# A change to a kernel

A Trainium2 kernel in Tile. Each change is traced through the code before it is run; then its result is given, and at the end why.

## The inputs

The reference program's inputs, by name, type and shape:

~~~text
L0_attn_a_x: float32 [2, 2048, 256]
L0_attn_a_gamma: float32 [256]
L0_attn_a_w_qkva: float32 [768, 256]
L0_attn_b_W_q: float32 [256, 1024]
L0_attn_b_W_k: float32 [256, 1024]
L0_attn_b_W_v: float32 [256, 1024]
L0_attn_b_W_o: float32 [1024, 256]
L0_ffn_W1: float32 [1024, 256]
L0_ffn_b1: float32 [1024]
L0_ffn_W2: float32 [256, 1024]
L0_ffn_b2: float32 [256]
~~~

## The kernel

This version passes the check below.

~~~python
from contextlib import ExitStack
import concourse.bass as bass
import concourse.tile as tile
from concourse import mybir
from concourse.masks import make_identity, make_upper_triangular
from concourse._compat import with_exitstack
FP = mybir.dt.float32
AF = mybir.ActivationFunctionType
ALU = mybir.AluOpType
AX = mybir.AxisListType
P = 128
B, T, D = 2, 2048, 256
ND = D // P
FF = 4 * D
NF = FF // P
H, DK = 16, 64
NPR = H * DK // P
NCH = B * T // P
CPB = T // P
BC = 4
BT = BC * P
NBLK = T // BT
CH = 64
SQ = 32
NQ = P // SQ
HF, HB, HD, HK = NF // 2, BT // 2, D // 2, H * DK // 2
LN_EPS = 1e-5
RMS_EPS = 1e-12
@with_exitstack
def kernel_body(
    ctx: ExitStack,
    tc: tile.TileContext,
    x: bass.AP,
    gamma: bass.AP,
    wqkva_t: bass.AP,
    w_q: bass.AP,
    w_k: bass.AP,
    w_v: bass.AP,
    w_o: bass.AP,
    w1_t: bass.AP,
    b1: bass.AP,
    w2_t: bass.AP,
    b2: bass.AP,
    out: bass.AP,
):
    nc = tc.nc
    xf = x.rearrange("b t d -> (b t) d")
    of = out.rearrange("b t d -> (b t) d")
    const = ctx.enter_context(tc.tile_pool(name="const", bufs=1))
    psum_pool = ctx.enter_context(tc.tile_pool(name="psum", bufs=1, space=bass.MemoryType.PSUM))
    rings = {"ps": list(range(8))}
    def bank(shape, name, tag="ps"):
        ring = rings[tag]
        ring.append(ring.pop(0))
        return psum_pool.tile(shape, FP, tag=f"bank{ring[-1]}", bufs=1, name=name)
    def three_rings():
        order = rings["ps"]
        rings.update(ps=order[:4], uT=order[4:6], oT=order[6:])
    x_sb = const.tile([P, NCH, D], FP, name="x_sb")
    b1_sb = const.tile([P, NF], FP, name="b1_sb")
    b2_sb = const.tile([P, D], FP, name="b2_sb")
    wq = const.tile([P, ND, H * DK], FP, tag="wq", name="wq")
    wk = const.tile([P, ND, H * DK], FP, tag="wk", name="wk")
    wv = const.tile([P, ND, H * DK], FP, tag="wv", name="wv")
    wo = const.tile([P, NPR, D], FP, name="wo")
    ident = const.tile([P, P], FP, name="ident")
    mask2 = const.tile([P, CH], FP, name="mask2")
    mhalf = const.tile([P, BC], FP, name="mhalf")
    wq_t = const.tile([P, 3, HK], FP, tag="wq_t", name="wq_t")
    wk_t = const.tile([P, 3, HK], FP, tag="wk_t", name="wk_t")
    wv_t = const.tile([P, 3, HK], FP, tag="wv_t", name="wv_t")
    norm_pool = ctx.enter_context(tc.tile_pool(name="norm", bufs=2))
    front_ctx = ctx.enter_context(ExitStack())
    early = front_ctx.enter_context(tc.tile_pool(name="early", bufs=1))
    wqkva = early.tile([P, ND, 3 * D], FP, name="wqkva")
    gam = early.tile([P, ND], FP, name="gam")
    w1 = early.tile([P, ND, FF], FP, name="w1")
    w2 = early.tile([P, NF, D], FP, name="w2")
    w1_s = early.tile([P, 3, HF * P], FP, name="w1_s")
    w2_t3 = early.tile([P, 3, HF, HD], FP, name="w2_t3")
    dram = ctx.enter_context(tc.tile_pool(name="dram", bufs=1, space=bass.MemoryType.DRAM))
    blocks = [b * CPB + k * BC for k in range(NBLK) for b in range(B)]
    def rows(ap, g0, n):
        return ap[g0 * P : (g0 + n) * P, :].rearrange("(c p) d -> p c d", p=P)
    for c in range(BC):
        g = blocks[0] + c
        (nc.scalar if c % 2 else nc.sync).dma_start(out=x_sb[:, g, :], in_=xf[g * P : (g + 1) * P, :])
    nc.scalar.dma_start(out=gam, in_=gamma)
    for part in (2, 1, 0):
        cols = slice(part * D, (part + 1) * D)
        nc.sync.dma_start(out=wqkva[:, :, cols], in_=wqkva_t[:, cols].rearrange("(c p) e -> p c e", p=P))
    nc.sync.dma_start(out=x_sb[:, blocks[1] : blocks[1] + BC, :], in_=rows(xf, blocks[1], BC))
    for c in range(ND):
        nc.sync.dma_start(out=w1[:, c, :], in_=w1_t[c * P : (c + 1) * P, :])
    nc.sync.dma_start(out=x_sb[:, blocks[2] : blocks[2] + BC, :], in_=rows(xf, blocks[2], BC))
    nc.sync.dma_start(out=w2, in_=w2_t.rearrange("(c p) e -> p c e", p=P))
    for g0 in blocks[3:]:
        nc.sync.dma_start(out=x_sb[:, g0 : g0 + BC, :], in_=rows(xf, g0, BC))
    for w_sb, w_in in ((wk, w_k), (wq, w_q), (wv, w_v), (wo, w_o)):
        nc.sync.dma_start(out=w_sb, in_=w_in.rearrange("(c p) e -> p c e", p=P))
    make_identity(nc, ident)
    mask = early.tile([P, P], FP, name="mask")
    make_upper_triangular(nc, mask, val=1.0, diag=False)
    nc.gpsimd.affine_select(
        out=mask, in_=mask, compare_op=ALU.not_equal, fill=1.0, base=0,
        pattern=[[-1, P]], channel_multiplier=1,
    )
    for c in range(2):
        r = slice(c * CH, (c + 1) * CH)
        nc.gpsimd.tensor_copy(mask2[r, :], mask[r, r])
    ones = early.tile([P, P], FP, name="ones")
    nc.vector.memset(ones, 1.0)
    nc.gpsimd.memset(mhalf, -0.5)
    nc.gpsimd.dma_start(out=b1_sb, in_=b1)
    nc.gpsimd.dma_start(out=b2_sb, in_=b2.partition_broadcast(P))
    def chunks(g0, n=BC):
        return list(range(g0, g0 + n))
    def norm_stats(pool, cs, rms=False, bias=False, between=None):
        n, g0 = len(cs), cs[0]
        st = pool.tile([P, BC, 6], FP, tag="st", name=f"st{g0}")
        mv = pool.tile([P, BC, 2], FP, tag="mv", name=f"mv{g0}")
        rs = pool.tile([P, BC], FP, tag="rs", name=f"rs{g0}")
        for c, g in enumerate(cs):
            nc.vector.bn_stats(st[:, c, :], x_sb[:, g, :])
            nc.vector.bn_aggr(mv[:, c, :], st[:, c, :])
            if between and c == n // 2 - 1:
                between()
        mean, var = mv[:, :n, 0], mv[:, :n, 1]
        r = rs[:, :n]
        if rms:
            nc.vector.tensor_scalar(r, var, LN_EPS, RMS_EPS * RMS_EPS / D, ALU.add, ALU.mult)
            nc.vector.tensor_tensor(r, r, var, ALU.max)
        else:
            nc.gpsimd.tensor_scalar_add(r, var, LN_EPS)
        nc.gpsimd.tensor_tensor(r, r, mhalf[:, :n], ALU.pow)
        nb = None
        if bias:
            nb = pool.tile([P, BC], FP, tag="nb", name=f"nb{g0}")
            nc.gpsimd.tensor_tensor(nb[:, :n], mean, r, ALU.mult)
            nc.gpsimd.tensor_scalar_mul(nb[:, :n], nb[:, :n], -1.0)
        return mv, rs, nb
    def norm_rows(pool, cs, stats, xn=None, **kw):
        mv, rs, nb = stats
        if xn is None:
            xn = pool.tile([P, len(cs), D], FP, tag="xn", name=f"xn{cs[0]}", **kw)
        for c, g in enumerate(cs):
            if nb is None:
                nc.vector.tensor_scalar(
                    xn[:, c, :], x_sb[:, g, :], mv[:, c, 0:1], rs[:, c : c + 1],
                    ALU.subtract, ALU.mult,
                )
            else:
                nc.scalar.activation(
                    xn[:, c, :], x_sb[:, g, :], AF.Identity,
                    bias=nb[:, c : c + 1], scale=rs[:, c : c + 1],
                )
        return xn
    def norm_turned(pool, cs, xn, rms=False, xnT=None, **kw):
        n, g0 = len(cs), cs[0]
        if xnT is None:
            xnT = pool.tile([P, ND, n * P], FP, tag="xnT", name=f"xnT{g0}", **kw)
        if not rms and ND * n * P <= 512:
            pt = bank([P, ND, n * P], f"pt{g0}")
            for d in range(ND):
                for c in range(n):
                    nc.tensor.transpose(
                        pt[:, d, c * P : (c + 1) * P], xn[:, c, d * P : (d + 1) * P], ident
                    )
            nc.scalar.copy(xnT, pt)
            return xnT
        xn = xn if isinstance(xn, list) else [xn]
        m = n // len(xn)
        for d in range(ND):
            pt = bank([P, n * P], f"pt{g0}_{d}")
            for c in range(n):
                nc.tensor.transpose(
                    pt[:, c * P : (c + 1) * P], xn[c // m][:, c % m, d * P : (d + 1) * P], ident
                )
            if rms:
                nc.scalar.activation(xnT[:, d, :], pt, AF.Copy, scale=gam[:, d : d + 1])
            else:
                nc.scalar.copy(xnT[:, d, :], pt)
        return xnT
    def ternary_sum(pool, w, name, on_vector):
        wf = w.rearrange("p c e -> p (c e)")
        n = wf.shape[1] // D
        part = pool.tile([P, n], FP, tag="part", name=f"part_{name}")
        if on_vector:
            nc.vector.tensor_reduce(
                part, wf.rearrange("p (a e) -> p a e", e=D), AX.X, ALU.add, apply_absolute_value=True
            )
            return part
        for k in range(n):
            size = pool.tile([P, D], FP, tag="abs", name=f"abs_{name}{k}")
            nc.scalar.activation(size, wf[:, k * D : (k + 1) * D], AF.Abs, accum_out=part[:, k : k + 1])
        return part
    def ternary_total(pool, part, name):
        tot = pool.tile([P, 1], FP, tag="tot", name=f"tot_{name}")
        nc.vector.tensor_reduce(tot, part, AX.X, ALU.add)
        return tot
    def ternary_scale(pool, w, tot, name):
        n = w.shape[1] * w.shape[2]
        pm = bank([P, 1], f"pm_{name}")
        nc.tensor.matmul(pm, lhsT=ones, rhs=tot, start=True, stop=True)
        hs = pool.tile([P, 1], FP, tag="hs", name=f"hs_{name}")
        nc.vector.tensor_scalar(hs, pm, 1.0 / (P * n), 1e-8, ALU.mult, ALU.max)
        nc.vector.tensor_scalar_mul(hs, hs, 0.5)
        nhs = pool.tile([P, 1], FP, tag="nhs", name=f"nhs_{name}")
        nc.vector.tensor_scalar_mul(nhs, hs, -1.0)
        return hs, nhs
    def ternary_part(pool, w, scale, part, name):
        hs, nhs = scale
        n = w.shape[1] * w.shape[2] // 4
        wf = w.rearrange("p c e -> p (c e)")[:, part * n : (part + 1) * n]
        t = pool.tile([P, n], FP, tag="t", name=f"t_{name}{part}")
        nc.vector.scalar_tensor_tensor(t, wf, hs, wf, ALU.is_gt, ALU.subtract)
        nc.vector.scalar_tensor_tensor(t, wf, nhs, t, ALU.is_lt, ALU.subtract)
        nc.gpsimd.tensor_tensor(wf, wf, t, ALU.subtract)
    def scan_part(pool, g0, n, xnT, e, last, between=None):
        nt = n * P
        ps = []
        for part in (2, 1, 0):
            pq = bank([P, BT], f"pq{g0}_{e}_{part}")
            col = part * D + e * P
            for d in range(ND):
                nc.tensor.matmul(
                    pq[:, :nt], lhsT=wqkva[:, d, col : col + P], rhs=xnT[:, d, :],
                    start=(d == 0), stop=(d == ND - 1),
                )
            ps.append(pq[:, :nt])
            if part == 2 and between:
                between()
        pa, pkv, pq = ps
        a = pool.tile([P, BT], FP, tag="a", name=f"a{g0}_{e}")
        nc.scalar.activation(a[:, :nt], pa, AF.Sigmoid)
        sc = pool.tile([P, BT], FP, tag="sc", name=f"sc{g0}_{e}")
        nc.vector.tensor_tensor_scan(sc[:, :nt], a[:, :nt], pkv, last.get(e, 0.0), ALU.mult, ALU.add)
        end = pool.tile([P, 1], FP, tag="end", bufs=6, name=f"end{g0}_{e}")
        nc.gpsimd.tensor_copy(end, sc[:, nt - 1 : nt])
        last[e] = end
        y = pool.tile([P, BT], FP, tag="y", name=f"y{g0}_{e}")
        nc.vector.tensor_tensor(y[:, :nt], sc[:, :nt], pq, ALU.mult)
        return y
    def scan_add(g0, n, ys):
        for e, y in enumerate(ys):
            py = bank([P, BC, P], f"py{g0}_{e}")
            for c in range(n):
                nc.tensor.transpose(py[:, c, :], y[:, c * P : (c + 1) * P], ident)
            xs = x_sb[:, g0 : g0 + n, e * P : (e + 1) * P]
            nc.vector.tensor_tensor(xs, xs, py[:, :n, :], ALU.add)
    def ffn_weights_in():
        lo, hi = slice(0, HF * P), slice(HF * P, FF)
        A11, A12, A21, A22 = w1[:, 0, lo], w1[:, 1, lo], w1[:, 0, hi], w1[:, 1, hi]
        S1, S2, S3, S4 = w1_s[:, 0, :], w1_s[:, 1, :], A21, w1_s[:, 2, :]
        nc.gpsimd.tensor_tensor(S1, A21, A22, ALU.add)
        nc.gpsimd.tensor_tensor(S2, S1, A11, ALU.subtract)
        nc.gpsimd.tensor_tensor(S3, A11, A21, ALU.subtract)
        nc.gpsimd.tensor_tensor(S4, A12, S2, ALU.subtract)
    def ffn_weights_out(first):
        lo, hi = slice(0, HF), slice(HF, NF)
        l, r = slice(0, HD), slice(HD, D)
        B11, B12, B21, B22 = w2[:, lo, l], w2[:, lo, r], w2[:, hi, l], w2[:, hi, r]
        T1, T2, T3, T4 = w2_t3[:, 0], w2_t3[:, 1], B12, w2_t3[:, 2]
        if first:
            nc.gpsimd.tensor_tensor(T1, B12, B11, ALU.subtract)
        else:
            nc.gpsimd.tensor_tensor(T2, B22, T1, ALU.subtract)
            nc.gpsimd.tensor_tensor(T3, B22, B12, ALU.subtract)
            nc.gpsimd.tensor_tensor(T4, B21, T2, ALU.subtract)
    kept = {}
    def ffn_weights_away():
        for nm, w in (("w1", w1), ("w1_s", w1_s), ("w2", w2), ("w2_t3", w2_t3)):
            kept[nm] = dram.tile(w.shape, FP, tag=f"d{nm}", name=f"d{nm}")
            nc.sync.dma_start(out=kept[nm], in_=w)
    def ffn_weights_back(nm, tag):
        w = const.tile(kept[nm].shape, FP, tag=tag, name=f"{nm}_back")
        nc.scalar.dma_start(out=w, in_=kept[nm])
        return w
    def weights_kv(w, t):
        l, r = slice(0, HK), slice(HK, H * DK)
        B11, B12, B21, B22 = w[:, 0, l], w[:, 0, r], w[:, 1, l], w[:, 1, r]
        T1, T2, T3, T4 = t[:, 0, :], t[:, 1, :], B12, t[:, 2, :]
        nc.gpsimd.tensor_tensor(T1, B12, B11, ALU.subtract)
        nc.gpsimd.tensor_tensor(T2, B22, T1, ALU.subtract)
        nc.gpsimd.tensor_tensor(T3, B22, B12, ALU.subtract)
        nc.gpsimd.tensor_tensor(T4, B21, T2, ALU.subtract)
    def ffn_rows(pool, g0, xnT, ts=None):
        if ts is None:
            t = pool.tile([P, 4, HB], FP, tag="xT", bufs=1, name=f"xT{g0}")
            ts = [t[:, i, :] for i in range(4)]
        l, r = slice(0, HB), slice(HB, BT)
        B11, B12, B21, B22 = xnT[:, 0, l], xnT[:, 0, r], xnT[:, 1, l], xnT[:, 1, r]
        T1, T2, T3, T4 = ts
        nc.gpsimd.tensor_tensor(T1, B12, B11, ALU.subtract)
        nc.gpsimd.tensor_tensor(T2, B22, T1, ALU.subtract)
        nc.gpsimd.tensor_tensor(T3, B22, B12, ALU.subtract)
        nc.gpsimd.tensor_tensor(T4, B21, T2, ALU.subtract)
        return xnT, ts
    def ffn_in(g0, rhs, hT, tags=("ps", "ps", "ps"), apart=False):
        xnT, (T1, T2, T3, T4) = rhs
        l, r = slice(0, HB), slice(HB, BT)
        lo, hi = slice(0, HF * P), slice(HF * P, FF)
        A11, A12, S3, A22 = w1[:, 0, lo], w1[:, 1, lo], w1[:, 0, hi], w1[:, 1, hi]
        S1, S2, S4 = w1_s[:, 0, :], w1_s[:, 1, :], w1_s[:, 2, :]
        B11, B21, B22 = xnT[:, 0, l], xnT[:, 1, l], xnT[:, 1, r]
        X, Y, Z = {}, {}, {}
        def product(at, a, name, tag, A, Bm):
            new = a not in at
            if new:
                at[a] = bank([P, 2, HB], f"h{name}{g0}_{a}", tag)
            for j in range(2):
                f = 2 * a + j
                nc.tensor.matmul(
                    at[a][:, j, :], lhsT=A[:, f * P : (f + 1) * P], rhs=Bm,
                    start=(new and j == 0), stop=True, skip_group_check=True,
                )
        def C(i, k, a):
            return hT[a + (2 if i == 2 else 0)][:, :, l if k == 1 else r]
        def gelu(i, k, a, src=None):
            for j in range(2):
                f = 2 * a + j + (HF if i == 2 else 0)
                out = C(i, k, a)[:, j, :]
                nc.scalar.activation(
                    out, out if src is None else src[:, j, :], AF.Gelu, bias=b1_sb[:, f : f + 1]
                )
        def p1(a):
            product(X, a, "x", tags[0], A11, B11)
            nc.scalar.copy(C(1, 1, a), X[a])
            if apart:
                nc.vector.tensor_tensor(C(1, 1, a), C(1, 1, a), Y[a], ALU.add)
        def p2(a):
            product(Y, a, "y", tags[1], A12, B21)
            if apart:
                return
            nc.vector.tensor_tensor(C(1, 1, a), C(1, 1, a), Y[a], ALU.add)
            if a == 1:
                gelu(1, 1, 0)
        def p6(a):
            product(X, a, "x", tags[0], S2, T2)
            nc.scalar.copy(C(1, 2, a), X[a])
            if apart:
                gelu(1, 1, a)
            elif a == 0:
                gelu(1, 1, 1)
        def p5(a):
            product(Z, a, "z", tags[2], S1, T1)
            nc.vector.tensor_copy(C(2, 2, a), Z[a])
        def p7(a):
            product(X, a, "x", tags[0], S3, T3)
            nc.vector.tensor_tensor(C(2, 2, a), C(2, 2, a), X[a], ALU.add)
            gelu(2, 2, a)
        def p3(a):
            product(Z, a, "z", tags[2], S4, B22)
            nc.vector.tensor_tensor(C(1, 2, a), C(1, 2, a), Z[a], ALU.add)
            if a == 1 or apart:
                gelu(1, 2, a)
        def p4(a):
            product(X, a, "x", tags[0], A22, T4)
            if a == 0 and not apart:
                gelu(1, 2, a)
            gelu(2, 1, a, X[a])
        if apart:
            order = [(p, a) for a in range(2) for p in (p2, p1, p5, p6, p7, p3, p4)]
        else:
            order = (
                (p1, 0), (p2, 0), (p1, 1), (p2, 1), (p6, 0), (p5, 0), (p6, 1), (p7, 0), (p5, 1), (p7, 1),
                (p3, 0), (p4, 0), (p3, 1), (p4, 1),
            )
        for p, a in order:
            p(a)
            yield
    def ffn_out(sums, g0, hT, store=False, tags=("ps", "ps", "ps")):
        l, r = slice(0, HB), slice(HB, BT)
        A11, A12 = [h[:, :, l] for h in hT[:2]], [h[:, :, l] for h in hT[2:]]
        A21, A22 = [h[:, :, r] for h in hT[:2]], [h[:, :, r] for h in hT[2:]]
        cl, cr = slice(0, HD), slice(HD, D)
        lo, hi = slice(0, HF), slice(HF, NF)
        B11, B21, B22, T3 = w2[:, lo, cl], w2[:, hi, cl], w2[:, hi, cr], w2[:, lo, cr]
        T1, T2, T4 = (w2_t3[:, i] for i in range(3))
        banks = {}
        def combine(out, a, b, op):
            for h in range(2):
                nc.vector.tensor_tensor(out[h], a[h], b[h], op)
        def product(name, tag, A, Bm, i, k):
            new = name not in banks
            if new:
                banks[name] = bank([P, 2, HD], f"o{name}{g0}", tag)
            for c in range(2):
                for f in range(HF):
                    nc.tensor.matmul(
                        banks[name][:, c, :], lhsT=A[f // 2][:, f % 2, c * P : (c + 1) * P], rhs=Bm[:, f, :],
                        start=(new and c == 0 and f == 0), stop=(f == HF - 1), skip_group_check=True,
                    )
            g = g0 + 2 * (i - 1)
            xs = x_sb[:, g : g + 2, cl if k == 1 else cr]
            nc.vector.tensor_tensor(xs, xs, banks[name], ALU.add)
        def room():
            t = next(sums)
            return [t[:, :2, :], t[:, 2:, :]]
        S1, S2 = room(), room()
        combine(S1, A21, A22, ALU.add)
        combine(S2, S1, A11, ALU.subtract)
        yield
        product("x", tags[0], A11, B11, 1, 1)
        S3, S4 = room(), room()
        combine(S3, A11, A21, ALU.subtract)
        combine(S4, A12, S2, ALU.subtract)
        yield
        product("z", tags[2], S1, T1, 2, 2)
        yield
        product("x", tags[0], S2, T2, 1, 2)
        yield
        product("y", tags[1], A12, B21, 1, 1)
        yield
        product("x", tags[0], S3, T3, 2, 2)
        yield
        product("z", tags[2], S4, B22, 1, 2)
        if store:
            nc.sync.dma_start(out=rows(of, g0, 2), in_=x_sb[:, g0 : g0 + 2, :])
        yield
        product("x", tags[0], A22, T4, 2, 1)
        if store:
            nc.sync.dma_start(out=rows(of, g0 + 2, 2), in_=x_sb[:, g0 + 2 : g0 + 4, :])
    def hidden_sums(pool, g0):
        t = pool.tile([P, 4, HF, HB], FP, tag="hS", bufs=1, name=f"hS{g0}")
        return (t[:, i] for i in range(4))
    def ffn_bias(g0):
        xs = x_sb[:, g0 : g0 + BC, :]
        nc.gpsimd.tensor_tensor(xs, xs, b2_sb.unsqueeze(1).to_broadcast([P, BC, D]), ALU.add)
    def hidden(pool, g0):
        t = pool.tile([P, NF, BT], FP, tag="hT", bufs=1, name=f"hT{g0}")
        return [t[:, 2 * i : 2 * i + 2, :] for i in range(NF // 2)]
    def run(steps, n=None):
        for _ in steps if n is None else zip(range(n), steps):
            pass
    def front(scan_pool, ffn_pool, tern_pool, then, later):
        last = [{} for _ in range(B)]
        units = [(blocks[0], 2), (blocks[0] + 2, 2)] + [(g0, BC) for g0 in blocks[1:]]
        st, xn, xnT, ys, fst, fn = {}, {}, {}, {}, {}, {}
        def s_(u, bias=True, between=None):
            g0, n = units[u]
            st[u] = norm_stats(scan_pool, chunks(g0, n), rms=True, bias=bias, between=between)
        def r_(u):
            xn[u] = norm_rows(scan_pool, chunks(*units[u]), st.pop(u))
        def t_(u):
            xnT[u] = norm_turned(scan_pool, chunks(*units[u]), xn.pop(u), rms=True)
        def q_(u, e, between=None):
            g0, n = units[u]
            ys.setdefault(u, []).append(scan_part(scan_pool, g0, n, xnT[u], e, last[g0 // CPB], between))
        def a_(u):
            scan_add(*units[u], ys.pop(u))
        def fs_(i):
            fst[i] = norm_stats(ffn_pool, chunks(blocks[i]), bias=True)
        def fr_(i):
            fn[i] = norm_rows(ffn_pool, chunks(blocks[i]), fst.pop(i), bufs=1)
        def ft_(i):
            fn[i] = norm_turned(ffn_pool, chunks(blocks[i]), fn[i], bufs=1)
        def fw_(i):
            fn[i] = ffn_rows(ffn_pool, blocks[i], fn[i])
        def tern(w, scale, part):
            ternary_part(tern_pool, w, scale, part, "w1" if w is w1 else "w2")
        scales = {}
        def quarters_1():
            scales[1] = ternary_scale(tern_pool, w1, tot1, "w1")
            tern(w1, scales[1], 0)
            tern(w1, scales[1], 1)
        def quarters_2():
            scales[2] = ternary_scale(tern_pool, w2, tot2, "w2")
            tern(w2, scales[2], 0)
        s_(0, bias=False)
        r_(0)
        s_(1, bias=False)
        r_(1)
        t_(0)
        q_(0, 0)
        s_(2)
        t_(1)
        q_(0, 1)
        tot1 = ternary_total(tern_pool, ternary_sum(tern_pool, w1, "w1", True), "w1")
        r_(2)
        q_(1, 0)
        s_(3)
        a_(0)
        t_(2)
        q_(1, 1)
        r_(3)
        q_(2, 0, quarters_1)
        sum2 = ternary_sum(tern_pool, w2, "w2", False)
        s_(4)
        a_(1)
        tern(w1, scales[1], 2)
        t_(3)
        q_(2, 1)
        r_(4)
        tern(w1, scales[1], 3)
        ffn_weights_in()
        tot2 = ternary_total(tern_pool, sum2, "w2")
        q_(3, 0)
        fs_(0)
        a_(2)
        t_(4)
        q_(3, 1, quarters_2)
        fr_(0)
        tern(w2, scales[2], 1)
        q_(4, 0)
        fs_(1)
        a_(3)
        tern(w2, scales[2], 2)
        ft_(0)
        q_(4, 1)
        fw_(0)
        tern(w2, scales[2], 3)
        for i in range(len(blocks)):
            u = i + 4
            g0 = blocks[i]
            hT = hidden(ffn_pool, g0)
            if i > 2 and i - 3 < len(later):
                later[i - 3]()
            if i == 2:
                ffn_weights_away()
            steps = ffn_in(g0, fn.pop(i), hT)
            run(steps, 4)
            if i == 0:
                ffn_weights_out(True)
                ffn_weights_out(False)
            elif i + 1 == len(blocks):
                then[0]()
            def middle():
                run(steps, 3)
                if u < len(units):
                    a_(u)
            def outputs():
                run(steps, 2)
                if i + 1 < len(blocks):
                    fr_(i + 1)
                else:
                    then[1]()
                if i > 0 and u + 1 < len(units):
                    r_(u + 1)
                run(steps, 2)
            def rest():
                nonlocal steps
                middle()
                run(steps)
                steps = ffn_out(hidden_sums(ffn_pool, g0), g0, hT)
                outputs()
            if i == 0:
                s_(5, between=rest)
            else:
                rest()
            run(steps, 1)
            if i + 1 < len(blocks):
                ft_(i + 1)
                fw_(i + 1)
                ffn_bias(blocks[i + 1])
                if i == 0:
                    r_(5)
                elif i == 1:
                    ffn_bias(blocks[0])
            else:
                then[2]()
            run(steps, 2)
            if u + 1 < len(units):
                t_(u + 1)
            run(steps)
            if u + 1 < len(units):
                q_(u + 1, 0)
            if i + 2 < len(blocks):
                fs_(i + 2)
            if u + 2 < len(units):
                s_(u + 2)
            if u + 1 < len(units):
                q_(u + 1, 1)
    def attention(keep, pool, state, last):
        halves = [slice(0, CH), slice(CH, P)]
        def feats(h, p):
            return slice(p * P + h * DK, p * P + (h + 1) * DK)
        steps = [(b, n) for n in range(CPB) for b in range(B)]
        d = [dict() for _ in steps]
        before = {}
        act, dve = nc.scalar.copy, nc.vector.tensor_copy
        def pair_sums(n):
            x = pairs[n]
            S = pool.tile([P, 4, P], FP, tag="S", bufs=1, name=f"S{n}")
            l, r = slice(0, P), slice(P, 2 * P)
            x11, x12, x21, x22 = x[:, 0, l], x[:, 1, l], x[:, 0, r], x[:, 1, r]
            for o, a, b_, op in (
                (S[:, 0, :], x21, x22, ALU.add), (S[:, 1, :], S[:, 0, :], x11, ALU.subtract),
                (S[:, 2, :], x11, x21, ALU.subtract), (S[:, 3, :], x12, S[:, 1, :], ALU.subtract),
            ):
                nc.gpsimd.tensor_tensor(o, a, b_, op)
            pairs[n] = x, S
        class Seven:
            def __init__(self, n, nm, tag):
                x, S = pairs[n]
                self.n, self.nm, self.tag = n, nm, tag
                l, r = slice(0, P), slice(P, 2 * P)
                lo, hi = slice(0, HK), slice(HK, 2 * HK)
                w, c = {"qT": (wq, wq_t), "kN": (wk, wk_t), "vN": (wv, wv_t)}[nm]
                self.A = {
                    1: x[:, 0, l], 2: x[:, 1, l], 4: x[:, 1, r],
                    3: S[:, 3, :], 5: S[:, 0, :], 6: S[:, 1, :], 7: S[:, 2, :],
                }
                self.B = {
                    1: w[:, 0, lo], 7: w[:, 0, hi], 2: w[:, 1, lo], 3: w[:, 1, hi],
                    4: c[:, 2, :], 5: c[:, 0, :], 6: c[:, 1, :],
                }
            def take(self):
                shape = [P, NPR, P] if self.nm == "qT" else [P, H * DK]
                bufs = 3 if self.nm == "kN" else 4
                o = [keep.tile(shape, FP, tag=self.nm, bufs=bufs, name=f"{self.nm}{b}_{self.n}") for b in range(B)]
                for b in range(B):
                    d[B * self.n + b][self.nm] = o[b]
                if self.nm == "qT":
                    lo, hi = slice(0, NPR // 2), slice(NPR // 2, NPR)
                    self.C = {11: o[0][:, lo, :], 12: o[0][:, hi, :], 21: o[1][:, lo, :], 22: o[1][:, hi, :]}
                else:
                    lo, hi = slice(0, HK), slice(HK, 2 * HK)
                    self.C = {11: o[0][:, lo], 12: o[0][:, hi], 21: o[1][:, lo], 22: o[1][:, hi]}
            def product(self, at, i, tag=None):
                new = tag is not None
                shape = [P, NPR // 2, P] if self.nm == "qT" else [P, HK]
                if new:
                    setattr(self, at, bank(shape, f"h{self.nm}{self.n}_{at}", tag))
                to = getattr(self, at)
                if self.nm == "qT":
                    for j in range(NPR // 2):
                        nc.tensor.matmul(
                            to[:, j, :], lhsT=self.B[i][:, j * P : (j + 1) * P], rhs=self.A[i],
                            start=(new and j == 0), stop=True, skip_group_check=True,
                        )
                else:
                    nc.tensor.matmul(
                        to, lhsT=self.A[i], rhs=self.B[i], start=new, stop=True, skip_group_check=True
                    )
            def add(self, c, at):
                nc.vector.tensor_tensor(self.C[c], self.C[c], getattr(self, at), ALU.add)
            def go(self, *which):
                for i in which:
                    if i == 2:
                        self.product("Y", 2, "ps")
                    elif i == 1:
                        self.take()
                        self.product("X", 1, self.tag)
                        act(self.C[11], self.X)
                    elif i == 0:
                        self.add(11, "Y")
                    elif i == 5:
                        self.product("Z", 5, self.tag)
                        act(self.C[22], self.Z)
                    elif i == 6:
                        self.product("X", 6)
                        act(self.C[12], self.X)
                    elif i == 7:
                        self.product("X", 7)
                        self.add(22, "X")
                    elif i == 3:
                        self.product("Z", 3)
                        self.add(12, "Z")
                    elif i == 4:
                        self.product("X", 4)
                        act(self.C[21], self.X)
        def turned(src, s, nm, tag):
            b, n = steps[s]
            t = pool.tile([P, NPR, P], FP, tag=tag, bufs=2, name=f"{nm}{b}_{n}")
            for g in range(2):
                pt = bank([P, 4, P], f"h{nm}{b}_{n}_{g}")
                for j in range(4):
                    nc.tensor.transpose(pt[:, j, :], src(4 * g + j), ident)
                nc.vector.tensor_copy(t[:, 4 * g : 4 * g + 4, :], pt)
            d[s][nm] = t
        mask8 = mask2.unsqueeze(1).to_broadcast([P, NPR, CH])
        def products(s, left, nm):
            b, n = steps[s]
            banks = [bank([P, NPR, CH], f"h{nm}{b}_{n}_{h}") for h in range(2)]
            for p in range(NPR):
                for c in range(2):
                    for h in range(2):
                        nc.tensor.matmul(
                            banks[h][halves[c], p, :], lhsT=d[s][left][halves[h], p, halves[c]],
                            rhs=d[s]["qT"][halves[h], p, halves[c]], start=True, stop=True,
                        )
            d[s][nm] = pool.tile([P, 2, NPR, CH], FP, tag=nm, bufs=1, name=f"{nm}{b}_{n}")
            for h in range(2):
                nc.vector.tensor_tensor(d[s][nm][:, h], banks[h], mask8, ALU.mult)
        def inter(s, sums, nm):
            b, n = steps[s]
            banks = [bank([P, NPR, CH], f"h{nm}{b}_{n}_{c}", nm) for c in range(2)]
            for p in range(NPR):
                for c in range(2):
                    if d[s][sums][c] is None:
                        continue
                    for h in range(2):
                        nc.tensor.matmul(
                            banks[c][halves[h ^ c], p, :], lhsT=d[s][sums][c][halves[h], p, :],
                            rhs=d[s]["qT"][halves[h], p, halves[c]],
                            start=(p == 0), stop=False, skip_group_check=True,
                        )
            d[s][nm + "b"] = banks
        def intra(s, sums, nat, pm, nm):
            b, n = steps[s]
            banks = d[s][nm + "b"]
            for p in range(NPR):
                for c in range(2):
                    for h in range(2):
                        nc.tensor.matmul(
                            banks[c][halves[h ^ c], p, :], lhsT=d[s][nat][halves[c], feats(h, p)],
                            rhs=d[s][pm][halves[c], h, p, :],
                            start=(d[s][sums][c] is None and p == 0), stop=True,
                            skip_group_check=True,
                        )
        def evict(s, nm, copy=act):
            b, n = steps[s]
            banks = d[s][nm + "b"]
            t = pool.tile([P, NPR, P], FP, tag=nm, bufs=2 if nm == "uT" else 1, name=f"{nm}{b}_{n}")
            copy(t[:, :, halves[0]], banks[0])
            for h in range(2):
                copy(t[halves[h], :, halves[1]], banks[1][halves[h ^ 1], :, :])
            d[s][nm] = t
        def update(s, left, right, sums):
            b, n = steps[s]
            prev = before.get((b, sums))
            last = n == CPB - 1
            banks = [bank([P, NPR, DK], f"h{sums}{b}_{n}_{c}") for c in range(1 if last else 2)]
            for p in range(NPR):
                for c in range(len(banks)):
                    for h in range(2):
                        nc.tensor.matmul(
                            banks[c][halves[h], p, :], lhsT=d[s][left][halves[c], feats(h, p)],
                            rhs=d[s][right][halves[c], feats(h, p)], start=True, stop=True,
                        )
            d[s][sums] = [prev]
            for c in range(len(banks)):
                t = state.tile([P, NPR, DK], FP, tag=f"{sums}{b}", bufs=3, name=f"{sums}{b}_{n}_{c}")
                if prev is None:
                    nc.vector.tensor_copy(t, banks[c])
                else:
                    nc.vector.tensor_tensor(t, prev, banks[c], ALU.add)
                d[s][sums].append(t)
                prev = t
            before[b, sums] = prev
        def outward(s, half):
            b, n = steps[s]
            if half == 0:
                d[s]["y"] = bank([P, D], f"hy{b}_{n}")
            py = d[s]["y"]
            for p in range(half * NPR // 2, (half + 1) * NPR // 2):
                nc.tensor.matmul(
                    py, lhsT=d[s]["oT"][:, p, :], rhs=wo[:, p, :],
                    start=(p == 0), stop=(p == NPR - 1),
                )
            if half == 1:
                xs = x_sb[:, b * CPB + n, :]
                nc.vector.tensor_tensor(xs, xs, py, ALU.add)
                d[s].clear()
        def turn_squares(s, nm, src):
            b, n = steps[s]
            sq = pool.tile([P, NQ, SQ, NPR], FP, tag="sq", bufs=2, name=f"s{nm}{b}_{n}")
            nc.vector.transpose(sq.rearrange("p b j q -> p b q j"), src)
            dr = dram.tile([NQ, SQ, NQ, SQ * NPR], FP, tag=f"d{nm}", bufs=3, name=f"d{nm}{b}_{n}")
            nc.sync.dma_start(out=dr.rearrange("a i b c -> (a i) b c"), in_=sq.rearrange("p b j q -> p b (j q)"))
            d[s]["d" + nm] = dr
        def turn_rows(s, nm):
            b, n = steps[s]
            raw = pool.tile([P, P, NPR], FP, tag="raw", bufs=2, name=f"r{nm}{b}_{n}")
            for b_ in range(NQ):
                nc.sync.dma_start(
                    out=raw[b_ * SQ : (b_ + 1) * SQ].rearrange("i (a j) q -> i a (j q)", a=NQ),
                    in_=d[s]["d" + nm][:, :, b_, :].rearrange("a i c -> i a c"),
                )
            d[s]["r" + nm] = raw
        def turn_end(s, nm):
            b, n = steps[s]
            t = pool.tile([P, NPR, P], FP, tag=nm, bufs=1, name=f"{nm}{b}_{n}")
            act(t, d[s]["r" + nm].rearrange("p t q -> p q t"))
            d[s][nm] = t
        def keys_out(s):
            turn_squares(s, "kT", d[s]["kN"].rearrange("t (q b i) -> t b q i", q=NPR, b=NQ))
        def units_out(s):
            turn_squares(s, "uN", d[s]["uT"].rearrange("f q (b i) -> f b q i", b=NQ))
        def units_end(s):
            turn_end(s, "uN")
            d[s]["uN"] = d[s]["uN"].rearrange("p a e -> p (a e)")
        def units(s):
            uT = d[s]["uT"]
            turned(lambda p: uT[:, p, :], s, "uN", "raw")
            d[s]["uN"] = d[s]["uN"].rearrange("p a e -> p (a e)")
        NS = len(steps)
        pair_sums(0)
        stats = norm_stats(norm_pool, pair(1), bias=True)
        k, q = Seven(0, "kN", "uT"), Seven(0, "qT", "oT")
        k.go(2, 1)
        q.go(2, 1)
        k.go(0, 5, 6)
        q.go(0, 5, 6)
        xn = norm_rows(norm_pool, pair(1), stats)
        k.go(7, 3)
        keys_out(0)
        turn_rows(0, "kT")
        q.go(7)
        k.go(4)
        q.go(3, 4)
        v = Seven(0, "vN", "oT")
        v.go(2, 1)
        v.go(0, 5, 6)
        update(0, "kN", "kN", "S")
        v.go(7, 3)
        keys_out(1)
        turn_end(0, "kT")
        for s in range(NS):
            first, n = s % 2 == 0, s // 2
            more = n + 1 < CPB
            inter(s, "S", "uT")
            products(s, "kT", "p1")
            if first and n + 2 < CPB:
                stats = norm_stats(norm_pool, pair(n + 2), bias=True)
            elif s == NS - 4:
                last.stats()
            elif s == NS - 2:
                last.second_stats()
            if s == 0:
                v.go(4)
                pairs[1] = norm_turned(norm_pool, pair(1), xn, bufs=1)
                pair_sums(1)
            if s % 2 == 1 and more:
                q, v = Seven(n + 1, "qT", "uT"), Seven(n + 1, "vN", "oT")
            if s == 1:
                q.go(2)
                v.go(2)
                keys_out(s + 1)
            elif s % 2 == 1 and s + 1 < NS:
                keys_out(s + 1)
            if s == 2:
                k = Seven(n + 1, "kN", "uT")
                k.go(2)
            if first and s > 0:
                units_end(s - 1)
            if s >= 3:
                outward(s - 3, 1)
            intra(s, "S", "kN", "p1", "uT")
            if s >= 2:
                intra(s - 2, "M", "vN", "p2", "oT")
            if s + 1 < NS:
                turn_rows(s + 1, "kT")
            evict(s, "uT")
            if not more:
                if s >= 2:
                    evict(s - 2, "oT")
                last.begin(first)
                fill = last.fill
                fill(2)
                if not first:
                    units_end(s - 1)
                    units(s)
                fill(2)
            elif first:
                if s != 2:
                    k = Seven(n + 1, "kN", "uT")
                    k.go(2)
                k.go(1)
                if s >= 2:
                    evict(s - 2, "oT")
                k.go(0, 5)
            else:
                if s >= 2:
                    evict(s - 2, "oT", dve)
                units_end(s - 1)
                units_out(s)
                turn_rows(s, "uN")
                if s > 1:
                    q.go(2)
                    v.go(2)
                q.go(1)
                v.go(1)
                q.go(0, 5)
                v.go(0, 5)
                q.go(6)
                v.go(6)
            if s == NS - 4:
                last.rows()
            elif s == NS - 1:
                last.second_rows()
            if s + 1 < NS:
                update(s + 1, "kN", "kN", "S")
            if s >= 1:
                update(s - 1, "uN", "vN", "M")
            if s == NS - 1:
                update(s, "uN", "vN", "M")
            elif first:
                units_out(s)
            if not more:
                fill(2)
            elif first:
                k.go(6, 3, 7)
            else:
                v.go(7)
                q.go(7)
                v.go(3, 4)
                q.go(3)
            if s + 1 < NS:
                turn_end(s + 1, "kT")
            if s >= 1:
                inter(s - 1, "M", "oT")
                products(s - 1, "uT", "p2")
            if not more:
                fill(1)
            elif first:
                k.go(4)
                if n + 2 < CPB:
                    xn = norm_rows(norm_pool, pair(n + 2), stats)
            else:
                q.go(4)
            if not first and s + 2 < NS:
                keys_out(s + 2)
            if first:
                turn_rows(s, "uN")
            if not first and n + 2 < CPB:
                pairs[n + 2] = norm_turned(norm_pool, pair(n + 2), xn, bufs=1)
                pair_sums(n + 2)
            elif s == NS - 3:
                last.turned()
            if s == NS - 4:
                last.weights("w1")
            elif s == NS - 3:
                last.weights("w2")
            if s >= 2:
                outward(s - 2, 0)
        last.out()
        outward(NS - 3, 1)
        intra(NS - 2, "M", "vN", "p2", "oT")
        evict(NS - 2, "oT")
        last.out()
        inter(NS - 1, "M", "oT")
        products(NS - 1, "uT", "p2")
        outward(NS - 2, 0)
        outward(NS - 2, 1)
        intra(NS - 1, "M", "vN", "p2", "oT")
        evict(NS - 1, "oT")
        last.out()
        outward(NS - 1, 0)
        outward(NS - 1, 1)
    pairs = {}
    def pair(n):
        return [b * CPB + n for b in range(B)]
    def attention_stats():
        pairs[0] = norm_stats(norm_pool, pair(0), bias=True)
    def attention_rows():
        pairs[0] = norm_rows(norm_pool, pair(0), pairs[0])
    def attention_turned():
        pairs[0] = norm_turned(norm_pool, pair(0), pairs[0], bufs=1)
    class Last:
        g0 = blocks[0]
        def __init__(self, keep, pool):
            self.keep, self.pool = keep, pool
        def room(self, tag, shape, name):
            return self.keep.tile(shape, FP, tag=tag, bufs=3 if tag == "kN" else 4, name=f"{name}{self.g0}")
        def stats(self, g0=None):
            g0 = self.g0 if g0 is None else g0
            self.st = [norm_stats(norm_pool, chunks(g0 + c, 2), bias=True) for c in (0, 2)]
        def rows(self, g0=None):
            g0 = self.g0 if g0 is None else g0
            self.xn = [norm_rows(norm_pool, chunks(g0 + c, 2), st) for c, st in zip((0, 2), self.st)]
        def second_stats(self):
            self.stats(blocks[1])
        def second_rows(self):
            self.rows(blocks[1])
        def turned(self):
            xnT = self.room("qT", [P, ND, BT], "xnT")
            norm_turned(None, chunks(self.g0), self.xn, xnT=xnT)
            ts = const.tile([P, 4, HB], FP, tag="wq_t", name="xT_last")
            self.rhs = ffn_rows(None, self.g0, xnT, [ts[:, i, :] for i in range(4)])
            ffn_bias(self.g0)
        def weights(self, nm):
            nonlocal w1, w1_s, w2, w2_t3
            if nm == "w1":
                w1, w1_s = ffn_weights_back("w1", "wk"), ffn_weights_back("w1_s", "wk_t")
            else:
                w2, w2_t3 = ffn_weights_back("w2", "wv"), ffn_weights_back("w2_t3", "wv_t")
        def begin(self, first):
            if first:
                self.hT = [None] * 4
                self.steps = ffn_in(self.g0, self.rhs, self.hT, ("uT", "ps", "uT"), apart=True)
            for i in range(2):
                at = 2 * i + (0 if first else 1)
                self.hT[at] = self.room("kN" if first else "vN", [P, 2, BT], f"hT{at}_")
        def fill(self, n):
            run(self.steps, n)
        def out(self):
            if not hasattr(self, "outs"):
                sums = (self.room(tag, [P, HF, HB], f"hS{i}_") for i, tag in enumerate(("qT", "qT", "kN", "vN")))
                self.outs = ffn_out(sums, self.g0, self.hT, True, ("uT", "ps", "oT"))
            run(self.outs, 1)
    by_hand = {
        mybir.EngineType.PE, mybir.EngineType.DVE, mybir.EngineType.Activation, mybir.EngineType.Pool,
    }
    with (
        tc.tile_pool(name="scan", bufs=2) as scan_pool,
        tc.tile_pool(name="ffn1", bufs=2) as ffn_pool,
        tc.tile_pool(name="tern", bufs=2) as tern_pool,
        tc.manual_schedule(engines=by_hand),
    ):
        warm = bank([P, P], "warm")
        for _ in range(12):
            nc.tensor.matmul(warm, lhsT=ones, rhs=ones, start=True, stop=True)
        table = scan_pool.tile([P, 1], FP, tag="table", name="table")
        nc.scalar.activation(table, ones[:, :1], AF.Sigmoid)
        front(
            scan_pool, ffn_pool, tern_pool, (attention_stats, attention_rows, attention_turned),
            [(lambda w=w, t=t: weights_kv(w, t)) for w, t in ((wk, wk_t), (wq, wq_t), (wv, wv_t))],
        )
    front_ctx.close()
    three_rings()
    with tc.tile_pool(name="keep", bufs=3) as keep_pool:
        with (
            tc.tile_pool(name="attn", bufs=1) as attn_pool,
            tc.tile_pool(name="state", bufs=1) as state_pool,
            tc.manual_schedule(engines=by_hand),
        ):
            last = Last(keep_pool, attn_pool)
            attention(keep_pool, attn_pool, state_pool, last)
        with tc.tile_pool(name="ffn2", bufs=1) as ffn_pool, tc.manual_schedule(engines=by_hand):
            tags = ("uT", "ps", "oT")
            steps = last.outs
            for i, g0 in enumerate(blocks):
                more = i + 1 < len(blocks)
                if more:
                    g1 = blocks[i + 1]
                if i > 0:
                    hT = hidden(ffn_pool, g0)
                    steps = ffn_in(g0, rhs, hT, tags)
                    run(steps, 4)
                    if more:
                        st = norm_stats(ffn_pool, chunks(g1), bias=True)
                    run(steps)
                    steps = ffn_out(hidden_sums(ffn_pool, g0), g0, hT, True, tags)
                    run(steps, 1)
                    if more:
                        xn = norm_rows(ffn_pool, chunks(g1), st)
                else:
                    xn = last.xn
                run(steps, 4 if i > 0 else 2)
                if more:
                    rhs = ffn_rows(ffn_pool, g1, norm_turned(ffn_pool, chunks(g1), xn))
                    ffn_bias(g1)
                run(steps)
def kernel(**inputs):
    import numpy as _np
    import concourse.bacc as _bacc
    import concourse.tile as _tile
    from concourse import mybir as _mybir
    from concourse.bass_utils import run_bass_kernel_spmd as _run
    def given(name):
        return _np.asarray(inputs[name])
    laid_out = {
        "x": given("L0_attn_a_x"),
        "gamma": given("L0_attn_a_gamma").reshape(ND, P).T,
        "wqkva_t": given("L0_attn_a_w_qkva").T,
        "w_q": given("L0_attn_b_W_q"),
        "w_k": given("L0_attn_b_W_k"),
        "w_v": given("L0_attn_b_W_v"),
        "w_o": given("L0_attn_b_W_o"),
        "w1_t": given("L0_ffn_W1").T,
        "b1": given("L0_ffn_b1").reshape(NF, P).T,
        "w2_t": given("L0_ffn_W2").T,
        "b2": given("L0_ffn_b2"),
    }
    nc = _bacc.Bacc("TRN2", target_bir_lowering=False, num_devices=1)
    arrays, args = {}, []
    for name, a in laid_out.items():
        a = _np.ascontiguousarray(a)
        arrays[f"in_{name}_dram"] = a
        args.append(nc.dram_tensor(f"in_{name}_dram", a.shape, _mybir.dt.from_np(a.dtype), kind="ExternalInput").ap())
    out = nc.dram_tensor("out_0_dram", (B, T, D), _mybir.dt.float32, kind="ExternalOutput").ap()
    with _tile.TileContext(nc) as tc:
        kernel_body(tc, *args, out)
    r = _run(nc, [arrays], core_ids=[0])
    return r.results[0]["out_0_dram"]
~~~

## The check

Each version is built for the chip and then run in the instruction-level simulator with its race detector on. The run must end, and the outputs must be finite and agree with the reference within bounds. A version can fail by a data race, a semaphore race, a deadlock, NaN or inf, wrong values, a read of memory that it has not written, or a refusal by the build. The simulator fills memory that was never written with NaN and refuses most reads of bytes that still belong to an earlier tile. Tile gives a tile its slot at its first write; tiles of one tag take their slots in the order in which the code first writes them, while other ready work may be reordered; a deadlock over slots is found when the kernel is built.

## Change 1, to the kernel above

~~~diff
--- before.py
+++ after.py
@@ -272,10 +272,13 @@
         for nm, w in (("w1", w1), ("w1_s", w1_s), ("w2", w2), ("w2_t3", w2_t3)):
             kept[nm] = dram.tile(w.shape, FP, tag=f"d{nm}", name=f"d{nm}")
             nc.sync.dma_start(out=kept[nm], in_=w)
-    def ffn_weights_back(nm, tag):
-        w = const.tile(kept[nm].shape, FP, tag=tag, name=f"{nm}_back")
-        nc.scalar.dma_start(out=w, in_=kept[nm])
-        return w
+    def ffn_weights_back(w):
+        for nm, t in w.items():
+            flat = "p c e -> p (c e)" if len(t.shape) == 3 else "p c f e -> p (c f e)"
+            t, k = t.rearrange(flat), kept[nm].rearrange(flat)
+            for c in range(0, t.shape[1], 2 * D):
+                nc.scalar.dma_start(out=t[:, c : c + 2 * D], in_=k[:, c : c + 2 * D])
+                yield
     def weights_kv(w, t):
         l, r = slice(0, HK), slice(HK, H * DK)
         B11, B12, B21, B22 = w[:, 0, l], w[:, 0, r], w[:, 1, l], w[:, 1, r]
@@ -833,8 +836,9 @@
             if s == 2:
                 k = Seven(n + 1, "kN", "uT")
                 k.go(2)
-            if first and s > 0:
+            if s > 0 and (first or not more):
                 units_end(s - 1)
+            last.part()
             if s >= 3:
                 outward(s - 3, 1)
             intra(s, "S", "kN", "p1", "uT")
@@ -850,7 +854,6 @@
                 fill = last.fill
                 fill(2)
                 if not first:
-                    units_end(s - 1)
                     units(s)
                 fill(2)
             elif first:
@@ -876,9 +879,8 @@
                 v.go(0, 5)
                 q.go(6)
                 v.go(6)
-            if s == NS - 4:
-                last.rows()
-            elif s == NS - 1:
+            last.part()
+            if s == NS - 1:
                 last.second_rows()
             if s + 1 < NS:
                 update(s + 1, "kN", "kN", "S")
@@ -886,8 +888,8 @@
                 update(s - 1, "uN", "vN", "M")
             if s == NS - 1:
                 update(s, "uN", "vN", "M")
-            elif first:
-                units_out(s)
+            if first and not more:
+                turn_end(s + 1, "kT")
             if not more:
                 fill(2)
             elif first:
@@ -897,7 +899,10 @@
                 q.go(7)
                 v.go(3, 4)
                 q.go(3)
-            if s + 1 < NS:
+            last.part()
+            if first:
+                units_out(s)
+            if more:
                 turn_end(s + 1, "kT")
             if s >= 1:
                 inter(s - 1, "M", "oT")
@@ -908,6 +913,8 @@
                 k.go(4)
                 if n + 2 < CPB:
                     xn = norm_rows(norm_pool, pair(n + 2), stats)
+                else:
+                    last.rows()
             else:
                 q.go(4)
             if not first and s + 2 < NS:
@@ -920,9 +927,11 @@
             elif s == NS - 3:
                 last.turned()
             if s == NS - 4:
-                last.weights("w1")
+                last.weights(True)
             elif s == NS - 3:
-                last.weights("w2")
+                last.part(None)
+                last.weights(False)
+            last.part()
             if s >= 2:
                 outward(s - 2, 0)
         last.out()
@@ -970,12 +979,18 @@
             ts = const.tile([P, 4, HB], FP, tag="wq_t", name="xT_last")
             self.rhs = ffn_rows(None, self.g0, xnT, [ts[:, i, :] for i in range(4)])
             ffn_bias(self.g0)
-        def weights(self, nm):
+        def weights(self, one):
             nonlocal w1, w1_s, w2, w2_t3
-            if nm == "w1":
-                w1, w1_s = ffn_weights_back("w1", "wk"), ffn_weights_back("w1_s", "wk_t")
+            pairs = (("w1", "wk"), ("w1_s", "wk_t")) if one else (("w2", "wv"), ("w2_t3", "wv_t"))
+            w = {nm: const.tile(kept[nm].shape, FP, tag=tag, name=f"{nm}_back") for nm, tag in pairs}
+            if one:
+                w1, w1_s = w.values()
             else:
-                w2, w2_t3 = ffn_weights_back("w2", "wv"), ffn_weights_back("w2_t3", "wv_t")
+                w2, w2_t3 = w.values()
+            self.parts = ffn_weights_back(w)
+        def part(self, n=1):
+            if hasattr(self, "parts"):
+                run(self.parts, n)
         def begin(self, first):
             if first:
                 self.hT = [None] * 4
~~~

### Trace

1. Hunks in order.
 - `ffn_weights_back(w)` becomes a generator: DMAs of `2 * D` = 512 columns on `nc.scalar`, from the DRAM tiles `kept[nm]` into const tiles.
 - `units_end(s - 1)` is now also called early when `not more`, with `last.part()` after it; its old call in the `not more` branch is removed.
 - `last.rows()` leaves the middle of step `NS - 4`; a `last.part()` stands there, and `second_rows` keeps its place.
 - `units_out(s)` for even steps moves behind the fill or `k.go(6, 3, 7)`; `turn_end(s + 1, "kT")` splits into a `first and not more` call and a `more` call.
 - `last.rows()` reappears as an else branch after `k.go(4)`.
 - `last.weights(True/False)`, `part(None)` and `part()` stand at the step's end. `weights` creates tiles of tags wk, wk_t, wv, wv_t and stores `self.parts`.

2. Shapes of the pieces. `w1` is [128, 2, 1024], flat 2048, so 4 pieces. `w1_s` is [128, 3, 512], flat 1536, so 3 pieces. `w2` is [128, 8, 256], 4 pieces. `w2_t3` is [128, 3, 4, 128], the one 4-D tile, flattened by "p c f e -> p (c f e)" to 1536, 3 pieces. 512 divides 2048 and 1536, so there is no short tail and nothing out of bounds. Source and destination flatten in the same order. Each set has 7 pieces, and the tile sizes equal the wk and wk_t slots, so space does not grow.

3. Are all pieces issued before their readers? `run(steps, 1)` is `zip(range(1), steps)`: the range is asked first, so one `next` per call and none lost when the range ends. `NS` = 32.
 - s = 28: `weights(True)`, then `part()`: w1 piece 0.
 - s = 29: the calls after the units_end test, after `v.go(6)` and before units_out issue w1 pieces 1, 2, 3. At the end `last.part(None)` runs the remainder: all three w1_s pieces. Then `weights(False)` replaces `self.parts`, and `part()` issues w2 piece 0.
 - s = 30: four calls, w2 pieces 1, 2, 3 and w2_t3 piece 0.
 - s = 31: w2_t3 pieces 1 and 2; the last two calls find the generator exhausted, which is harmless.
 The first reader of w1 is `last.begin(first)` and `fill(2)` at s = 30, after all 7 pieces of set one. `ffn_out` starts in `last.out()` after the loop, after all of set two. Both bodies are generators that look up `w1` and `w2` when first advanced, so they see the rebound names. No read precedes its write in program order.

4. Do the new tiles overwrite live weights? wk and wk_t: the last `Seven(n + 1, "kN")` is for n + 1 = 15 at s = 28, through `k.go(4)`, which stands above `last.weights(True)`. wv and wv_t: `v.go(3, 4)` at s = 29 stands above `weights(False)`. The w1_s tile is created at s = 28 but first written at s = 29; wk_t is idle by then. w2_t3 takes wv_t at s = 30, likewise idle. Each first write waits for the release of the one slot, which depends on all earlier accessors. On ACT that wait is for matmuls that stand on PE no later than the last product, whose result ACT already copies earlier (`act(self.C[21], self.X)`), so it cannot wait on later ACT work.

5. Names. Inside `weights`, `pairs` is a local that shadows the outer dictionary; the method does not use the outer one. `hasattr(self, "parts")` keeps the calls before s = 28 empty. The `nonlocal` line stays. This closes.

6. Is `last.rows()` called exactly once, between its neighbours? The else sits under `elif first` (with `more`) and `n + 2 < CPB` false: n = 14 only, s = 28. `last.stats()` ran earlier in that step and `last.turned()` comes at s = 29. The two xn tiles take the two norm slots; the previous xn, for pair 15, was turned at s = 27. `second_stats` replaces `self.st` only at s = 30. The read of x_sb chunks 0 to 3 still precedes `ffn_bias(self.g0)` in `turned`.

7. `units_end`, by step. s = 28 and 30 are first: early call, as before. s = 29 is odd with `more`: the early test is false and the call in the odd branch remains. s = 31: early call, and the old one is gone, so there is no double. It reads raw uN30, written by `turn_rows(30, "uN")` at the end of step 30. Its uN slot (bufs 1) held uN29, read last by `update(29, ...)` in step 30. `units(31)` then takes a raw slot and `update(30)`, `update(31)` follow. Order is intact.

8. `turn_end(s + 1, "kT")`: for s = 0 to 29 under `if more`, for s = 30 under `first and not more`, for s = 31 none. That is each of kT1 to kT31 once. kT has one buffer; `products(s, "kT", "p1")` reads the old one at the step's start, before the new write.

9. Can the early `turn_end(31, "kT")` hang? It waits for `turn_rows(31, "kT")`, which needs a raw slot: kT30 was consumed in step 29 and uN29 by `units_end(29)` at the start of step 30. Its DRAM source comes from `keys_out(31)` in step 29. Suspicion: could the Sync queue place the uN30 square store ahead of these loads? That store needs the DVE transpose, which now follows fill(2) on DVE, whose adds follow ACT copies behind turn_end(31). With the hand order fixed on ACT and DVE, that store becomes ready only after the loads have been placed, so the scheduler cannot put it first. No cycle.

10. The moved `units_out(s)`: it reads uT(s), evicted earlier in the step; uT has two buffers and `products(s, "uT", "p2")` comes in step s + 1. `turn_rows(s, "uN")` at the step's end still follows, so `d[s]["duN"]` exists. The order of tiles in sq, duN and raw: at s = 30, raw is kT31 then uN30, as before. The sq order is also as before, since even steps have no keys_out.

11. PSUM banks: none of the moved calls calls `bank`, so the ring sequence and the bank of every matmul group are unchanged; `start` flags are untouched. No new VectorE or PSUM operand appears. The new DMAs are plain fp32 from DRAM to SBUF on ACT; the Trainium skill (DMA page) lists a plain transfer from ACT as hardware-generated and legal.

12. Do pieces complete independently? The same page says two DMAs on one queue are not ordered and that completion semaphores are what order a reader. Tile records each piece as its own write of the tile, and a matmul over a region waits on the pieces it overlaps, so piecewise arrival does not expose stale bytes.

13. Weighing. No step left a fault. The riskiest new access is ffn_in's read of w1_s at s = 30, whose pieces do not all fit the single calls of step 29; the line `last.part(None)` closes it. Next is the earlier turn_end(31), closed by the raw slots freed in steps 29 and 30. The forecast is a pass, with residual doubt about the builder's slot scheduling.

Verdict before the run: it passes the check (chance of passing: 88 in 100).

### Result

The version passed the check. It also gave the right result on a Trainium2 chip.

## Why change 1 passed

A near version read memory that it had not written, or went out of bounds:

~~~text
RuntimeError: Attempt to read data for sbuf tensor w1_s_back_13149 (id: 868) accessed memory that's potentially conflicting with
  - wk_t_72 (line 70, id: 17)
~~~

From that version to this one:

~~~diff
--- before.py
+++ after.py
@@ -930,5 +930,5 @@
                 last.weights(True)
             elif s == NS - 3:
-                last.part(2)
+                last.part(None)
                 last.weights(False)
             last.part()
~~~

The easiest place to break was step s = 29, where set one must be fully issued before `self.parts` is replaced. `w1` is 2048 columns flat and `w1_s` is 1536, so at 512 columns a piece the generator yields 4 + 3 = 7 pieces. One goes at the end of s = 28, and the first three of the four `last.part()` calls of s = 29 take the other three of `w1`. All three `w1_s` pieces remain when `last.part(None)` is reached. `run` with `n` of None exhausts the generator, and only then does `last.weights(False)` overwrite `self.parts`.

The near version had `last.part(2)`: columns 0 to 1023 of `w1_s` were loaded, and columns 1024 to 1535, `w1_s[:, 2, :]`, never were. The message names a read of `w1_s_back` that conflicts with `wk_t`, the tile that held that slot. The reader is likely `S4` in `p3(0)` at s = 30, the first use of that slice. The deciding rule, that most reads of bytes still owned by an earlier tile are refused, this one among them, comes from the stated check and the message. Set two needs no such line: 1 + 4 calls cover five pieces, and two of the four calls of s = 31 finish it.

The trace in hindsight. Steps 3 and 13 decided it: they counted 7 pieces and named `last.part(None)`, which the near message bears out. Step 9 is false in "whose adds follow ACT copies behind turn_end(31)". The third fill at s = 30 runs `p7` and `p3`; the ACT copy `p3` adds onto is in `p6`, the fourth generator step, issued before `turn_end(31)`, and `p7` adds onto a DVE copy from `p5`. The DVE transpose therefore does not wait for that `turn_end` through those adds, so no cycle closes through them even if the store is placed first. Its placement claim for the Sync queue was a guess about the scheduler. The build and the chip run settle the doubt about slots.

To carry over. When a bulk load is split into a generator advanced at fixed points, count pieces against calls up to the line that replaces the generator, and check that the remainder is drained there before the first reader.
